# A change to a kernel

A Trainium2 kernel in raw Bass. Each change is traced through the code before it is run; then its result is given, and at the end why.

## The inputs

The reference program's inputs, by name, type and shape:

~~~text
L0_attn_x: float32 [32, 256, 128]
L0_attn_Wqkv: float32 [128, 384]
L0_attn_bqkv: float32 [384]
L0_attn_W1p: float32 [128, 64]
L0_attn_W2p: float32 [128, 64]
L0_attn_plucker_scale: float32 [16]
L0_attn_Wout: float32 [128, 128]
L0_attn_bout: float32 [128]
L0_ffn_weight_q: int8 [128, 128]
L0_ffn_weight_scale: float32 [128]
L0_ffn_bias: float32 [128]
L1_attn_Wc_down: float32 [128, 64]
L1_attn_Wq_up: float32 [64, 128]
L1_attn_Wkv_up: float32 [64, 16]
L1_attn_Wc_proj: float32 [128, 128]
L1_ffn_wqkv: float32 [2, 128, 1536]
L1_ffn_q_scale: float32 [2, 64]
L1_ffn_k_scale: float32 [2, 64]
L1_ffn_wo: float32 [2, 512, 128]
L1_ffn_ln_g: float32 [2, 128]
L1_ffn_ln_b: float32 [2, 128]
L1_ffn_w1: float32 [2, 128, 682]
L1_ffn_b1: float32 [2, 682]
L1_ffn_w2: float32 [2, 341, 128]
L1_ffn_b2: float32 [2, 128]
~~~

## The kernel

This version passes the check below. Parts that the changes do not touch are left out, as marked.

~~~python
from contextlib import ExitStack
import concourse.bass as bass
from concourse import mybir
P = 128
T = 256
NT = T // P
D = 128
H = 16
DH = D // H
R = 4
G = H // R
W = P // R
QC = 64
NC = T // QC
DEPTH = 4
QDEPTH = 6
# ... lines 17 to 22 stand in the diff
HL = H * NL
WH = 8
WD = 64
INNER = WH * WD
WIN = 64
NW = T // WIN
HP = WH // 2
HID = 341
# ... lines 31 to 41 left out
def build(nc, ins, out, NB, phases=("A", "B", "C0", "D0", "C1", "D1"), debug=None):
    ctx = ExitStack()
    with ctx:
        def sb(name, shape, dt=F32):
            return ctx.enter_context(nc.sbuf_tensor(name, shape, dt))
# ... lines 47 to 56 left out
        def S(name):
            name = goes_on.get(name, (name,))[0]
            if name not in sems:
                sems[name] = ctx.enter_context(nc.semaphore(name))
            return sems[name]
        def at(name, count):
            return count + goes_on.get(name, (name, 0))[1] * NB
        def seen(count):
            return not isinstance(count, int) or count > 0
        def carry(eng):
            eng.sem_inc(S("carried"), 1)
        def scratch(name):
            return nc.dram_tensor(name, (NB * T, D), F32, kind="Internal").ap()
# ... lines 70 to 74 left out
        nat = ctx.enter_context(nc.psum_tensor("nat", [P, 4, 512], F32))
        t_ps = ctx.enter_context(nc.psum_tensor("t_ps", [P, 2, 512], F32))
        bank6, bank7 = (ctx.enter_context(nc.psum_tensor(f"bank{k}", [P, 512], F32)) for k in (6, 7))
        bank4, bank5 = t_ps[:, 0], t_ps[:, 1]
# ... lines 79 to 100 left out
        mask_f = sb("mask_f", [P, W])
        wc_down = sb("wc_down", [P, 64])
        wq_up = sb("wq_up", [64, G, P])
        wk_up = sb("wk_up", [64, P])
        wv_up = sb("wv_up", [64, DH])
# ... lines 106 to 114 stand in the diff
        rstd = sb("rstd", [P, NT])
        xn = sb("xn", [P, DEPTH, NT, D])
# ... lines 117 to 134 stand in the diff
        kT = sb("kT", [P, QDEPTH, G, T])
        v_blk = sb("v_blk", [P, QDEPTH, NC, R, 2, W])
        negmax = sb("negmax", [P, R, 2, NC])
        negmax_T = sb("negmax_T", [P, W])
        pT = sb("pT", [P, 2, 2 * R * QC * (1 + 2 + 3 + 4)])
        part = sb("part", [P, 2 * T])
# ... lines 141 to 154 stand in the diff
        hy = sb("hy", [P, 2, NT, D])
        hT = sb("hT", [P, 2, T])
        sq = sb("sq", [P, 2, NT, INNER])
        rot = sb("rot", [P, NT, 2, INNER])
        rot2 = sb("rot2", [P, NT, 2, INNER])
        wss = sb("wss", [P, 2, NT * WH])
        q_rn = sb("q_rn", [P, 2, NT, WH])
        k_rn = sb("k_rn", [P, NT * WH])
        kn = sb("kn", [P, NT, INNER])
        wqT = sb("wqT", [P, 2, HP, T])
        wkT = sb("wkT", [P, 2, HP, T])
        wv = sb("wv", [P, 2, 3, WH, WD + 1])
        wnegmax = sb("wnegmax", [P, NT, 2, HP])
        wbias = sb("wbias", [P, NT, 2, HP])
        winv = sb("winv", [P, NT, 2, HP])
        wprobs = sb("wprobs", [P, NT, 2, HP, 2 * WIN])
# ... lines 171 to 181 stand in the diff
        drstd = sb("drstd", [P, NT])
        hn = sb("hn", [P, NT, D])
        hnT = sb("hnT", [P, 2, T])
        gel = sb("gel", [P, 3, T])
        hid = sb("hid", [P, 2, 3, T])
        x2t = sb("x2t", [P, 2, NT, D])
        hres = sb("hres", [P, 2, NT, D])
        hb = sb("hb", [P, NT, D])
# ... lines 190 to 200 stand in the diff
                    for layer, part in enumerate(parts):
                        i = g - SECOND * layer
                        if i >= -1:
                            part(i, seg, lambda s: 0 <= i - s < NB,
                                 lambda s: -LAG * layer <= i - s < NB - LAG * (1 - layer))
# ... lines 206 to 218 left out
        def sp_causal(sp, layer):
            base = layer * NB
            def load(i, n, m):
                if layer == 1:
                    sp.wait_ge(S("stored"), 16 * (i + 1))
# ... lines 224 to 231 left out
            def load_again(i, n, m):
# ... lines 233 to 235 left out
                if seen(n):
                    sp.wait_ge(S("xr"), 16 * n)
                    carry(sp)
                sp.dma_start(xr[:, m], tile_of(x_in if layer == 0 else x1_d, i)).then_inc(S("xr"), 16)
            def maxima_in(n, m):
                sp.wait_ge(S("ntr"), n + 1)
                carry(sp)
                for j in range(2):
                    for half in range(2):
                        rows = QC * j + W * half
                        to = qT[ONE:P:W, n % QDEPTH, 2 * j:2 * j + 2].rearrange("p k (c h w) -> p (k c) h w", c=NC, h=2)
                        sp.dma_start(to[:, :, half], negmax_T[rows:rows + W]).then_inc(S("neg"), 16)
            def xn_out(i, n, m):
                sp.wait_ge(S("xn"), n + 1)
                carry(sp)
                if seen(i):
                    sp.wait_ge(S("xn_stored"), 16 * i)
                    carry(sp)
                sp.dma_start(tile_of(xn_d, i), xn[:, m]).then_inc(S("xn_stored"), 16)
            def store(i, n, m):
                sp.wait_ge(S("added"), n + 1)
                carry(sp)
                if seen(n):
# ... lines 259 to 267 stand in the diff
                elif (layer, seg) == (0, 1):
                    if on(4):
                        load_again(*at_stage(4))
                elif (layer, seg) == (0, 2):
                    if on(-1):
                        load(*at_stage(-1))
                    if late(6):
                        store(*at_stage(6))
                elif (layer, seg) == (1, 0):
                    if on(5):
                        load_again(*at_stage(5))
                elif (layer, seg) == (1, 1):
                    if on(3):
                        maxima_in(*at_stage(3)[1:])
                elif (layer, seg) == (1, 2):
                    if on(-1):
                        load(*at_stage(-1))
                    if late(5):
                        store(*at_stage(5))
                elif (layer, seg) == (1, 3):
                    if on(0):
                        xn_out(*at_stage(0))
# ... lines 290 to 293 left out
        def load_shifted(sp, src, i, par, name):
            half = D // 2
            sp.dma_start(hs[:, par, :, 0:half], natural(src, i)[:, :, 0:half]).then_inc(S(name), 16)
            sp.dma_start(hs[1:P, par, 0, half:D], src[bass.ds(i * T, P - 1), half:D]).then_inc(S(name), 16)
            sp.dma_start(hs[:, par, 1, half:D], src[bass.ds(i * T + P - 1, P), half:D]).then_inc(S(name), 16)
        c_src, c_dst = (xn_d, h_d[1]), (h_d[0], h_d[2])
        d_src, d_dst = (h_d[0], h_d[2]), (h_d[1], out_d)
        def sp_window(sp, layer):
            base = layer * NB
            def step(i, par, on):
# ... lines 304 to 312 stand in the diff
                    load_shifted(sp, c_src[layer], i + 1, 1 - par, "c_hs")
                if last:
                    sp.wait_ge(S("c_added1"), at("c_added1", no + 1))
                    carry(sp)
                    if seen(16 * no):
                        sp.wait_ge(S("c_stored"), 16 * no)
# ... lines 319 to 326 stand in the diff
                        carry(sp)
                    sp.dma_start(hx[:, par], natural(c_src[layer], i)).then_inc(S("c_hx"), 16)
                    sp.wait_ge(S("c_v1"), at("c_v1", nf + 1))
                    sp.wait_ge(S("c_v0"), nf + 1)
                    carry(sp)
# ... lines 332 to 337 left out
                    sp.dma_start(wv[0:WIN, par, 2], wv[WIN:P, par, 0]).then_inc(S("c_vm"), 16)
                    sp.dma_start(wv[WIN:P, par, 2], wv[0:WIN, par, 1]).then_inc(S("c_vm"), 16)
            return step
        def sp_ffn(sp, layer):
            base = layer * NB
            def step(i, par, on):
                ahead, front, core, last = on
# ... lines 345 to 361 stand in the diff
                    sp.dma_start(hx[:, 1 - par], natural(d_src[layer], i - 1)).then_inc(S("d_hx"), 16)
                    if layer == 1:
# ... lines 364 to 369 stand in the diff
        def _(sp):
# ... lines 371 to 374 left out
            for dst, name in loads:
                sp.dma_start(dst[:], ins[name]).then_inc(S("consts"), 16)
            sp.dma_start(w_lines[:].rearrange("p a h c -> p (a h c)"), ins["w_lines"]).then_inc(S("consts"), 16)
            for dst, name in ((w_out, "w_out"), (b_vcol, "b_vcol"), (w_proj, "w_proj")):
                sp.dma_start(dst[:], ins[name]).then_inc(S("consts"), 16)
# ... lines 380 to 408 stand in the diff
            for k, name in enumerate(debug or []):
                src = {"x1": x1_d, "x2": x2_d, "xn": xn_d, "hA": h_d[0], "hD": h_d[1], "hA1": h_d[2]}[name]
                sp.dma_start(out[k], src).then_inc(S("out"), 16)
            if debug:
                sp.wait_ge(S("out"), 16 * len(debug))
        def pool_causal(pool, layer):
            base = layer * NB
            tt = nc.gpsimd.tensor_tensor
            def rstd_of(n, m):
                pool.wait_ge(S("vare"), n + 1)
                tt(rstd[:], vare[:], neg_half[:, 0:NT], ALU.pow).then_inc(S("rstd"), 1)
            def line_differences(n, m):
                pool.wait_ge(S("prod"), n + 1)
                if seen(n):
                    pool.wait_ge(S("ql"), n)
                tt(lines[:], prod[:, 0], prod[:, 1], ALU.subtract).then_inc(S("lines"), 1)
            def line_squares(n, m):
                pool.wait_ge(S("lines"), n + 1)
                if seen(n):
                    pool.wait_ge(S("lss_raw"), n)
                tt(lines2[:], lines[:], lines[:], ALU.mult).then_inc(S("lines2"), 1)
# ... lines 430 to 434 left out
            def key_lines(n, m):
                pool.wait_ge(S("ql"), n + 1)
                tt(lines_of(ka, m), lines_of(qa, m, True), j_coef[:], ALU.mult).then_inc(S("kl"), 1)
            def residual_a(n, m):
                pool.wait_ge(S("xr"), 16 * (n + 1))
                if seen(n - 3):
                    pool.wait_ge(S("stored"), 16 * (n - 3))
                tt(res[:, m], xr[:, m], bias1[:], ALU.add).then_inc(S("res_a"), 1)
            def residual_b(n, m):
                pool.wait_ge(S("ffn"), n + 1)
                pool.wait_ge(S("res_a"), n + 1)
                tt(res[:, m], res[:, m], ffn[:, m], ALU.add).then_inc(S("res_out"), 1)
            def step(i, seg, on, late):
                def do(what, s, *args):
                    if on(s):
                        what(*args, base + i - s, (base + i - s) % DEPTH)
                if (layer, seg) == (0, 0):
                    do(rstd_of, 0)
                    do(residual_b, 5)
                    do(line_norms, 2)
                elif (layer, seg) == (0, 3):
                    do(key_lines, 2)
                    do(residual_a, 4)
                    do(line_differences, 1)
# ... lines 459 to 464 stand in the diff
            tt = nc.gpsimd.tensor_tensor
            def step(i, par, on):
                if not on[1]:
                    return
                n = base + i
                def add_halves(t, a):
                    pool.wait_ge(S(f"c_rot{t}{a}"), n + 1)
                    tt(rot[:, t, a], rot[:, t, a], rot2[:, t, a], ALU.add).then_inc(S(f"c_rs{t}{a}"), 1)
                add_halves(1, 1)
                add_halves(0, 1)
                pool.wait_ge(S("c_ss"), at("c_ss", 2 * n + 1))
                tt(k_rn[:], wss[:, 1], neg_half[:, 0:NT * WH], ALU.pow).then_inc(S("c_krn"), 1)
                pool.wait_ge(S("c_krn"), n + 1)
                for t in range(NT):
                    pool.wait_ge(S(f"c_rs{t}1"), n + 1)
                    if seen(n):
                        pool.wait_ge(S("c_T11"), n)
                    tt(kn[:, t].rearrange("p (h d) -> p h d", h=WH), rot[:, t, 1].rearrange("p (h d) -> p h d", h=WH),
                       bc(k_rn[:, WH * t:WH * t + WH], WD), ALU.mult).then_inc(S("c_kn"), 1)
                add_halves(0, 0)
                add_halves(1, 0)
                pool.wait_ge(S("c_ss"), at("c_ss", 2 * n + 2))
                if seen(n - 1):
                    pool.wait_ge(S("c_exp1"), at("c_exp1", n - 1))
                tt(q_rn[:, par].rearrange("p t h -> p (t h)"), wss[:, 0], neg_half[:, 0:NT * WH],
                   ALU.pow).then_inc(S("c_rn"), 1)
            return step
        def pool_ffn(pool, layer):
            base = layer * NB
            tt = nc.gpsimd.tensor_tensor
            def step(i, par, on):
                ahead, front, core, last = on
                n, nf = base + i - 1, base + i
                if core:
                    pool.wait_ge(S("d_hx"), 16 * (n + 1))
# ... lines 500 to 510 stand in the diff
                            pool.wait_ge(S("d_x2"), 16 * i)
                        tt(hres[:, 1 - par], hb[:], x2t[:, 1 - par], ALU.add).then_inc(S("d_res"), 1)
                if ahead:
                    pool.wait_ge(S("d_vare"), at("d_vare", nf + 2))
                    if seen(nf + 1):
                        pool.wait_ge(S("d_hn"), at("d_hn", nf + 1))
                    tt(drstd[:], dvare[:], neg_half[:, 0:NT], ALU.pow).then_inc(S("d_rstd"), 1)
            return step
# ... lines 519 to 525 left out
        def _(pool):
            nc.gpsimd.memset(neg_half[:], -0.5).then_inc(S("setup"), 1)
            nc.gpsimd.memset(v_blk[:], 0.0).then_inc(S("setup"), 1)
            nc.gpsimd.memset(qa[:], 0.0).then_inc(S("setup"), 1)
            nc.gpsimd.memset(ka[:], 0.0).then_inc(S("setup"), 1)
# ... lines 531 to 535 left out
            nc.gpsimd.memset(ka[:].rearrange("p m t h w -> p (m t h) w")[:, :, ONE:ONE + 1], 1.0).then_inc(S("setup"), 1)
# ... lines 537 to 551 stand in the diff
            tr = nc.tensor.transpose
            def mask(tile, columns, which, r, j):
                rows = slice(QC * (r // 2), QC * (r // 2) + QC)
                mm(tile[QC * j:QC * j + QC, columns[0]:columns[1]].rearrange("p (k s) -> p k s", k=2)[:, :, columns[2]:columns[2] + QC],
# ... lines 556 to 672 left out
            def heads_T(tile, jg, n, m, out):
                for g in (2 * jg, 2 * jg + 1):
                    for t in range(NT):
                        c0 = T * (g % 2) + P * t
# ... lines 677 to 715 left out
            def step(i, seg, on, late):
# ... lines 717 to 779 left out
        gate_bank = [slot_bank[0][0], slot_bank[0][1], slot_bank[1][0]]
        unit_ps = [nat[:, 2 * t:2 * t + 2] for t in range(NT)]
        front_bank = (bank4, bank5, bank6, bank7)
        def head_out(t):
            return unit_ps[t][:, :, 0:HP * (WD + 1)].rearrange("p r (h d) -> p r h d", h=HP)
        def pe_window(pe, layer):
# ... lines 786 to 816 left out
            def values(t, n, par):
# ... lines 818 to 823 left out
                for r in range(2):
                    for hp in range(HP):
                        for j in range(2):
                            tokens = ((0, 0), (2, 1))[t][j]
                            last = mm(head_out(t)[WIN * j:WIN * j + WIN, r, hp], wpT[:, t, r, hp, WIN * j:WIN * j + WIN],
                                      wv[:, par, tokens, 2 * hp + r], start=True, stop=True, skip_group_check=True,
                                      tile_position=(0, WIN * j))
                last.then_inc(S(f"c_pv{t}"), 1)
            def out_T(t, n):
                pe.wait_ge(S(f"c_on{t}"), at(f"c_on{t}", n + 1))
                for hp in range(HP):
                    last = tr(unit_ps[t][:, 0, P * hp:P * hp + P], on[:, t, P * hp:P * hp + P], ident[:])
                last.then_inc(S(f"c_oT_ps{t}"), 1)
# ... lines 837 to 843 stand in the diff
                k = 2 * (1 - a) + t
                if a == 1 and t == 1:
                    pe.wait_ge(S("c_hT"), nf + 1)
# ... lines 847 to 857 stand in the diff
                    if a == 1:
# ... lines 859 to 866 left out
                    for hp in (2 * j, 2 * j + 1):
                        for t in range(NT):
                            c0 = T * (hp % 2) + P * t
                            heads = kn[:, t, P * hp:P * hp + P] if a else rot[:, t, 0, P * hp:P * hp + P]
                            last = tr(ps[:, c0:c0 + P], heads, ident[:])
                    last.then_inc(S(f"c_T{a}{j}"), 1)
            def hidden_T(nf, par):
# ... lines 874 to 879 stand in the diff
            def step(i, par, on):
# ... lines 881 to 917 left out
            return step
        def pe_ffn(pe, layer):
            base = layer * NB
            def step(i, par, on):
                ahead, front, core, last = on
# ... lines 923 to 935 stand in the diff
                        x = nc.tensor.transpose(bank5[:, P * t:P * t + P], hn[:, t], ident[:])
                    x.then_inc(S("d_xT"), 1)
                if core:
# ... lines 939 to 945 stand in the diff
                    pe.wait_ge(S("d_hid"), at("d_hid", no + 1))
                    if seen(no):
# ... lines 948 to 954 stand in the diff
        @block.tensor
        def _(pe):
            pe.wait_ge(S("consts_done"), 1)
# ... lines 958 to 974 stand in the diff
            def exponentials(u, n, m):
# ... lines 976 to 983 left out
            def part_out(n, m):
# ... lines 985 to 987 left out
                copy(part[:], bank6[:]).then_inc(S("part"), 1)
            def transposed_out(n, m):
# ... lines 990 to 992 left out
                copy(oT[:], bank6[:, 0:T]).then_inc(S("oT"), 1)
# ... lines 994 to 1012 left out
            def values_out(n, m):
# ... lines 1014 to 1016 left out
                for j in range(2):
# ... lines 1018 to 1020 left out
                    c0 = 0 if layer == 0 else T
# ... lines 1022 to 1038 left out
            def step(i, seg, on, late):
# ... lines 1040 to 1086 left out
        def act_window(act, layer):
            base = layer * NB
            copy = nc.scalar.copy
            def softmax(t, n, par):
                act.wait_ge(S(f"c_bias{t}"), at(f"c_bias{t}", n + 1))
                for r in range(2):
                    for hp in range(HP):
                        h = 2 * hp + r
                        last = nc.scalar.activation(wprobs[:, t, r, hp], unit_ps[t][:, r, P * hp:P * hp + P], ACT.Exp,
                                                    bias=wbias[:, t, r, hp:hp + 1], scale=q_rn[:, par, t, h:h + 1])
# ... lines 1097 to 1122 left out
            def step(i, par, on):
                ahead, front, core, last = on
                n, nf, no = base + i - 1, base + i, base + i - 2
                if front:
                    act.wait_ge(S("c_xT"), nf + 1)
                    copy(hT[:, par], front_bank[3][:, 0:T]).then_inc(S("c_hT"), 1)
                if last:
                    out_T(1, no)
                if front:
                    square(nf, 1, 1)
                    square(nf, 0, 1)
                if core:
                    softmax(0, n, 1 - par)
                if front:
                    square(nf, 1, 0)
                    square(nf, 0, 0)
                if core:
                    probs_out(0, n)
                    softmax(1, n, 1 - par)
                if front:
                    val_out(nf, 1, par)
                    val_out(nf, 0, par)
                if core:
                    probs_out(1, n)
                    out_T(0, n)
                if front:
                    heads_out(nf, 1, par)
                    heads_out(nf, 0, par)
            return step
        def act_ffn(act, layer):
            base = layer * NB
            def step(i, par, on):
                ahead, front, core, last = on
                n, nf, no = base + i - 1, base + i, base + i - 2
                if core:
                    if seen(n):
                        act.wait_ge(S("d_hid"), at("d_hid", n))
# ... lines 1160 to 1172 stand in the diff
                    if seen(16 * no):
                        act.wait_ge(S("d_stored"), at("d_stored", 16 * no))
                        carry(act)
                    act.dma_start(natural(d_dst[layer], i - 2), hres[:, par]).then_inc(S("d_stored"), 16)
            return step
# ... lines 1178 to 1192 stand in the diff
                    dve.wait_ge(S("ntr"), n)
                c, rp = query_unit(u)
# ... lines 1195 to 1261 left out
                v.tensor_scalar(xq[:, m], xround[:], -ROUND, 127.0, ALU.add, ALU.min).then_inc(S("xq"), 1)
# ... lines 1263 to 1303 left out
            def step(i, seg, on, late):
# ... lines 1305 to 1346 left out
                elif (layer, seg) == (1, 2):
                    do_late(add_out, 5)
                    do(negmax_of, 2, 3)
                    do(negmax_of, 2, 4)
# ... lines 1351 to 1356 stand in the diff
            v = nc.vector
            def rotate(nf, t, a):
                ps = front_bank[2 * (1 - a) + t]
                dve.wait_ge(S(f"c_sq{t}{a}"), nf + 1)
                if seen(nf):
                    if a == 0:
                        dve.wait_ge(S("c_T00"), nf)
                        dve.wait_ge(S("c_T01"), nf)
                    else:
# ... lines 1366 to 1377 stand in the diff
                dve.wait_ge(S(f"c_sq0{a}"), nf + 1)
# ... lines 1379 to 1384 left out
                v.tensor_reduce(wss[:, a], sq[:, a].rearrange("p t (h d) -> p (t h) d", h=WH), axis=AX,
                                op=ALU.add).then_inc(S("c_ss_raw"), 1)
                dve.wait_ge(S("c_ss_raw"), at("c_ss_raw", count + 1))
                v.tensor_scalar(wss[:, a], wss[:, a], LINE_EPS2, None, ALU.max).then_inc(S("c_ss"), 1)
            def negmax_of(t, n, par):
# ... lines 1390 to 1395 left out
                v.tensor_tensor(wbias[:, t], wnegmax[:, t], q_rn[:, par, t].rearrange("p (h r) -> p r h", r=2),
                                ALU.mult).then_inc(S(f"c_bias{t}"), 1)
            def divide(t, n):
                dve.wait_ge(S(f"c_pv{t}"), at(f"c_pv{t}", n + 1))
                v.reciprocal(winv[:, t], head_out(t)[:, :, :, WD]).then_inc(S(f"c_inv{t}"), 1)
# ... lines 1401 to 1411 left out
            def step(i, par, on):
                ahead, front, core, last = on
                n, nf, no = base + i - 1, base + i, base + i - 2
                if core:
                    negmax_of(0, n, 1 - par)
                if front:
                    rotate(nf, 1, 1)
                if last:
                    add_out(1, no, par)
                if front:
                    rotate(nf, 0, 1)
                    square_sums(nf, 1)
                if core:
                    negmax_of(1, n, 1 - par)
                if front:
                    rotate(nf, 0, 0)
                if core:
                    divide(0, n)
                if front:
                    rotate(nf, 1, 0)
                    square_sums(nf, 0)
                if core:
                    divide(1, n)
                    add_out(0, n, 1 - par)
            return step
        def dve_ffn(dve, layer):
            base = layer * NB
            v = nc.vector
            def step(i, par, on):
                ahead, front, core, last = on
                n, nf, no, cp = base + i - 1, base + i, base + i - 2, 1 - par
                na = base + i + 1
                if front:
# ... lines 1445 to 1450 left out
                    x.then_inc(S("d_hn"), 1)
                if ahead:
                    dve.wait_ge(S("d_hs"), 48 * (na + 1))
                    if seen(na):
                        dve.wait_ge(S("d_hn"), at("d_hn", na))
# ... lines 1456 to 1459 left out
                    dve.wait_ge(S("d_stats"), at("d_stats", na + 1))
# ... lines 1461 to 1464 left out
                    dve.wait_ge(S("d_mv"), at("d_mv", na + 1))
                    v.tensor_scalar(dvare[:], dmv[:, :, 1], LN_EPS, None, ALU.add).then_inc(S("d_vare"), 1)
                if core:
                    dve.wait_ge(S("d_a"), at("d_a", n + 1))
                    if seen(n - 1):
                        dve.wait_ge(S("d_y"), at("d_y", n - 1))
# ... lines 1471 to 1477 stand in the diff
                    dve.wait_ge(S("d_res"), at("d_res", no + 1))
                    v.tensor_tensor(hres[:, par].rearrange("p t d -> p (t d)"), bank4[:, 0:T],
                                    hres[:, par].rearrange("p t d -> p (t d)"), ALU.add).then_inc(S("d_added"), 1)
            return step
        @block.vector
        def _(dve):
# ... lines 1484 to 1503 left out
            v.tensor_scalar(wq_up[:], wq_up[:], DH ** -0.5, None, ALU.mult)
            v.tensor_tensor(bias1[:], bias1[:], bias0[:], ALU.add).then_inc(S("bias_dve"), 1)
            v.tensor_copy(b_vrow[:], b_vcol[:].broadcast_to([P, P])).then_inc(S("consts_done"), 1)
            dve.wait_ge(S("bias_dve"), 1)
            dve.wait_ge(S("bv_ps"), 1)
            for t in range(NT):
# ... lines 1510 to 1529 stand in the diff
    PI, PJ = [0, 0, 0, 1, 1, 2], [1, 2, 3, 2, 3, 3]
    w1p = np.asarray(i["L0_attn_W1p"]).reshape(D, H, 4)
    w2p = np.asarray(i["L0_attn_W2p"]).reshape(D, H, 4)
    wqkv = np.asarray(i["L0_attn_Wqkv"])
    rows = lambda a, n=P: np.ascontiguousarray(np.broadcast_to(np.asarray(a), (n,) + np.asarray(a).shape))
# ... lines 1535 to 1571 left out
    scale = ((np.arange(0, WD, 2) + 0.4 * WD) / (1.4 * WD))[None, :] ** ((pos - T // 2) / (WIN // 2))[:, None]
    cos, sin = np.cos(ang), np.sin(ang)
    both = lambda x, y: np.concatenate([x, y], axis=1)
    trig = np.stack([8.0 * both(cos * scale, cos * scale), 8.0 * both(-sin * scale, sin * scale),
# ... lines 1576 to 1579 left out
    a["wmask_f"] = np.tile(m, (2, 1)).astype(f)
    for l in range(2):
# ... lines 1582 to 1588 left out
        w2 = np.zeros((3, P, D), f)
        w2.reshape(-1, D)[0:HID] = g("w2")
        a[f"w2_{l}"] = w2.transpose(1, 0, 2)
        b1 = np.zeros((2, 3 * P), f)
        b1[:, 0:HID] = g("b1").reshape(2, HID)
        a[f"b1_{l}"] = b1.reshape(6, P).T
        a[f"b2_{l}"] = rows(np.tile(g("b2"), (NT, 1)))
        a[f"lgb_{l}"] = np.stack([g("ln_g"), g("ln_b")], axis=1)
    return {k: np.ascontiguousarray(x) for k, x in a.items()}
def kernel(**inputs):
# ... lines 1599 to 1604 left out
    ins = {k: nc.dram_tensor(f"in_{k}", a.shape, mybir.dt.from_np(a.dtype), kind="ExternalInput").ap()
# ... lines 1606 to 1610 left out
~~~

## The check

Each version is built for the chip and then run in the instruction-level simulator with its race detector on. The run must end, and the outputs must be finite and agree with the reference within bounds. A version can fail by a data race, a semaphore race, a deadlock, NaN or inf, wrong values, a read of memory that it has not written, or a refusal by the build. The simulator fills memory that was never written with NaN and refuses most reads of bytes that still belong to an earlier tile.

## Change 1, to the kernel above

~~~diff
--- before.py
+++ after.py
@@ -17,6 +17,9 @@
 LAG = 2
 SEGS = 4
 LATEST = 8
+NWEIGHTS = 18
+WEIGHTS_AT = 6
+PREPARE_AT = 20
 ONE = DH + 6
 HW = DH + 1
 NL = 6
@@ -106,9 +109,17 @@
         w_proj = sb("w_proj", [P, D])
         shared = ctx
         ctx = ExitStack()
+        qa = sb("qa", [P, DEPTH, NT, H, W])
+        ka = sb("ka", [P, DEPTH, NT, H, W])
+        ffn = sb("ffn", [P, DEPTH, NT, D])
+        xq = sb("xq", [P, DEPTH, NT, D], BF16)
+        xqT = sb("xqT", [P, DEPTH, T], BF16)
+        pl = sb("pl", [P, 2, 2, NT * H, 4])
+        prod = sb("prod", [P, 2, NT * H, NL])
+        lines = sb("lines", [P, NT * H, NL])
+        lines2 = sb("lines2", [P, NT * H, NL])
+        xround = sb("xround", [P, NT, D])
         xt = sb("xt", [P, DEPTH, NT, D])
-        xr = sb("xr", [P, DEPTH, NT, D])
-        res = sb("res", [P, DEPTH, NT, D])
         stats = sb("stats", [P, NT, 6])
         mv = sb("mv", [P, NT, 2])
         vare = sb("vare", [P, NT])
@@ -117,18 +128,8 @@
         amax = sb("amax", [P, NT])
         xscale = sb("xscale", [P, DEPTH, NT])
         xinv = sb("xinv", [P, NT])
-        xround = sb("xround", [P, NT, D])
-        xq = sb("xq", [P, DEPTH, NT, D], BF16)
-        ffn = sb("ffn", [P, DEPTH, NT, D])
         xnT = sb("xnT", [P, DEPTH, T])
-        xqT = sb("xqT", [P, DEPTH, T], BF16)
         latT = sb("latT", [64, DEPTH, T])
-        qa = sb("qa", [P, DEPTH, NT, H, W])
-        ka = sb("ka", [P, DEPTH, NT, H, W])
-        pl = sb("pl", [P, 2, 2, NT * H, 4])
-        prod = sb("prod", [P, 2, NT * H, NL])
-        lines = sb("lines", [P, NT * H, NL])
-        lines2 = sb("lines2", [P, NT * H, NL])
         lss = sb("lss", [P, NT * H])
         lrn = sb("lrn", [P, NT * H])
         qT = sb("qT", [P, QDEPTH, G, T])
@@ -141,14 +142,21 @@
         inv = sb("inv", [P, NT * 2 * R, 2])
         heads_out = sb("heads_out", [P, NT, D])
         oT = sb("oT", [P, T])
+        xr = sb("xr", [P, DEPTH, NT, D])
+        res = sb("res", [P, DEPTH, NT, D])
         ctx.close()
         ctx = shared
-        w3 = sb("w3", [P, 3 * INNER])
-        wo = sb("wo", [P, HP, D])
+        w3 = sb("w3", [P, 2, 3 * INNER])
+        wo = sb("wo", [P, 2, HP, D])
+        qk_sc = sb("qk_sc", [P, 2, NT, 4, WD])
+        w1 = sb("w1", [P, 2, 2 * HID])
+        w2 = sb("w2", [P, 2, 3, D])
+        b1 = sb("b1", [P, 2, 6])
+        b2 = sb("b2", [P, 2, NT, D])
+        lgb = sb("lgb", [P, 2, 2])
         trig_c = sb("trig_c", [P, NT, 4, WD])
-        trig = sb("trig", [P, NT, 4, WD])
-        qk_sc = sb("qk_sc", [P, NT, 4, WD])
         wmask_f = sb("wmask_f", [P, 2 * WIN])
+        trig = sb("trig", [P, 2, NT, 4, WD])
         wmask_bf = sb("wmask_bf", [P, 2, HP, 2 * WIN], BF16)
         hs = sb("hs", [P, 2, NT, D])
         hx = sb("hx", [P, 2, NT, D])
@@ -171,11 +179,6 @@
         wpT = sb("wpT", [P, NT, 2, HP, P])
         on = sb("on", [P, NT, INNER])
         woT = sb("woT", [P, NT, HP, P])
-        w1 = sb("w1", [P, 2 * HID])
-        w2 = sb("w2", [P, 3, D])
-        b1 = sb("b1", [P, 6])
-        b2 = sb("b2", [P, NT, D])
-        lgb = sb("lgb", [P, 2])
         dstats = sb("dstats", [P, NT, 6])
         dmv = sb("dmv", [P, NT, 2])
         dvare = sb("dvare", [P, NT])
@@ -190,11 +193,19 @@
         block = ctx.enter_context(nc.Block())
         def bc(ap, n):
             return ap.unsqueeze(len(ap.shape)).broadcast_to(list(ap.shape) + [n])
-        def pipeline(eng, step):
+        def local_pipeline(eng, local, gated, skip=()):
             def on(i):
                 return tuple(0 <= i + s < NB for s in (1, 0, -1, -2))
-            for i in range(-1, NB + 2):
-                step(i, i % 2, on(i))
+            parts = [local(eng, 0), gated(eng, 0), local(eng, 1), gated(eng, 1)]
+            order = [(0, i) for i in range(-1, NB - 1)]
+            for k in range(4):
+                behind = [(k + 1, -1), (k, NB - 1)] if eng is nc.sync else [(k, NB - 1), (k + 1, -1)]
+                behind += [(k, NB)]
+                behind += [(k + 1, 0), (k, NB + 1), (k + 1, 1)] if k % 2 == 0 and eng not in (nc.tensor, nc.scalar) else [(k, NB + 1), (k + 1, 0), (k + 1, 1)]
+                order += [x for x in behind if x[0] < 4] + [(k + 1, i) for i in range(2, NB - 1) if k < 3]
+            for k, i in order:
+                if (k, i) not in skip:
+                    parts[k](i, i % 2, on(i))
         def causal_pipeline(eng, parts):
             for g in range(-1, SECOND + NB + LATEST):
                 for seg in range(SEGS):
@@ -259,9 +270,28 @@
                     sp.wait_ge(S("stored"), 16 * n)
                     carry(sp)
                 sp.dma_start(tile_of(x1_d if layer_of(n) == 0 else x2_d, n % NB), res[:, m]).then_inc(S("stored"), 16)
+            weights = [(tile[:, k], ins[f"{name}_{k}"]) for k in range(2) for tile, name in
+                       ((w3, "w3"), (wo, "wo"), (qk_sc, "qk_sc"), (w1, "w1"), (w2, "w2"), (b1, "b1"), (b2, "b2"), (lgb, "lgb"))]
+            weights += [(trig_c[:], ins["trig_c"]), (wmask_f[:], ins["wmask_f"])]
+            assert len(weights) == NWEIGHTS
+            def later_weights(k):
+                if k == 0:
+                    sp.wait_ge(S("k_ps"), 2 * NB)
+                    sp.wait_ge(S("v_ps"), NB)
+                    sp.wait_ge(S("res_out"), NB)
+                for dst, src in weights[2 * k:2 * k + 2]:
+                    sp.dma_start(dst, src).then_inc(S("w_consts"), 16)
+            def first_hidden():
+                sp.wait_ge(S("w_zeros"), 1)
+                sp_window(sp, 0)(-1, 1, (True, False, False, False))
             def step(i, seg, on, late):
                 def at_stage(s):
                     return i - s, base + i - s, (base + i - s) % DEPTH
+                if (layer, seg) == (1, 3):
+                    if 0 <= i - WEIGHTS_AT < (NWEIGHTS + 1) // 2:
+                        later_weights(i - WEIGHTS_AT)
+                    if i == PREPARE_AT + HP + 1:
+                        first_hidden()
                 if (layer, seg) == (0, 0):
                     if on(4):
                         maxima_in(*at_stage(4)[1:])
@@ -304,9 +334,17 @@
                 ahead, front, core, last = on
                 nf, no, na = base + i, base + i - 2, base + i + 1
                 if ahead:
-                    if seen(na - 1):
-                        sp.wait_ge(S("c_xT"), na - 1)
-                        carry(sp)
+                    if layer == 0:
+                        sp.wait_ge(S("xn_stored"), 16 * (na + 1))
+                        if i + 1 >= 2:
+                            sp.wait_ge(S("c_xT"), na - 1)
+                    else:
+                        sp.wait_ge(S("d_stored"), at("d_stored", 16 * (i + 2)))
+                        if i + 1 < 2:
+                            sp.wait_ge(S("d_hn"), at("d_hn", NB - 1 + i + 1))
+                        else:
+                            sp.wait_ge(S("c_xT"), na - 1)
+                    carry(sp)
                     if seen(48 * na):
                         sp.wait_ge(S("c_hs"), 48 * na)
                         carry(sp)
@@ -319,8 +357,11 @@
                         carry(sp)
                     sp.dma_start(natural(c_dst[layer], i - 2), hy[:, par]).then_inc(S("c_stored"), 16)
                 if front:
-                    if seen(nf - 1):
+                    if i >= 2:
                         sp.wait_ge(S("c_added1"), at("c_added1", nf - 1))
+                        carry(sp)
+                    elif layer == 1:
+                        sp.wait_ge(S("d_res"), at("d_res", NB - 1 + i))
                         carry(sp)
                     if seen(16 * nf):
                         sp.wait_ge(S("c_hx"), 16 * nf)
@@ -345,17 +386,22 @@
                 n, nf, no = base + i - 1, base + i, base + i - 2
                 na = base + i + 1
                 if ahead:
-                    if seen(na - 1):
+                    sp.wait_ge(S("c_stored"), 16 * (na + 1))
+                    if i + 1 < 2:
+                        sp.wait_ge(S("c_xT"), NB * (layer + 1) - 1 + i + 1)
+                    else:
                         sp.wait_ge(S("d_hn"), at("d_hn", na - 1))
-                        carry(sp)
+                    carry(sp)
                     if seen(48 * na):
                         sp.wait_ge(S("d_hs"), 48 * na)
                         carry(sp)
                     load_shifted(sp, d_src[layer], i + 1, 1 - par, "d_hs")
                 if core:
-                    if seen(n - 1):
+                    if i - 1 < 2:
+                        sp.wait_ge(S("c_added1"), at("c_added1", NB * (layer + 1) - 1 + i - 1))
+                    else:
                         sp.wait_ge(S("d_res"), at("d_res", n - 1))
-                        carry(sp)
+                    carry(sp)
                     if seen(16 * n):
                         sp.wait_ge(S("d_hx"), 16 * n)
                         carry(sp)
@@ -364,6 +410,7 @@
                         if seen(16 * (i - 1)):
                             sp.wait_ge(S("d_x2"), 16 * (i - 1))
                             carry(sp)
+                        sp.wait_ge(S("stored"), 16 * (NB + i))
                         sp.dma_start(x2t[:, 1 - par], natural(x2_d, i - 1)).then_inc(S("d_x2"), 16)
             return step
         @block.sync
@@ -380,29 +427,8 @@
             assert len(loads) + 1 + 3 == NCONST
             sp.wait_ge(S("setup"), NSETUP)
             causal_pipeline(sp, [sp_causal(sp, layer) for layer in range(2)])
-            sp.wait_ge(S("xn_stored"), 16 * NB)
-            if seen(16 * NB * len([p for p in phases if p in "AB"])):
-                sp.wait_ge(S("stored"), 16 * NB * len([p for p in phases if p in "AB"]))
-                carry(sp)
-            for layer in range(2):
-                if f"C{layer}" not in phases:
-                    continue
-                if layer == 1:
-                    sp.wait_ge(S("d_stored"), at("d_stored", 16 * NB))
-                w_loads = [(w3, "w3"), (wo, "wo"), (qk_sc, "qk_sc"), (w1, "w1"), (w2, "w2"), (b1, "b1"), (b2, "b2"),
-                           (lgb, "lgb")]
-                for dst, name in w_loads:
-                    sp.dma_start(dst[:], ins[f"{name}_{layer}"]).then_inc(S("w_consts"), 16)
-                if layer == 0:
-                    sp.dma_start(trig_c[:], ins["trig_c"]).then_inc(S("w_consts"), 16)
-                    sp.dma_start(wmask_f[:], ins["wmask_f"]).then_inc(S("w_consts"), 16)
-                    sp.sem_inc(S("room"), 1)
-                    sp.wait_ge(S("w_zeros"), 2)
-                pipeline(sp, sp_window(sp, layer))
-                sp.wait_ge(S("c_stored"), 16 * NB * (layer + 1))
-                if f"D{layer}" not in phases:
-                    continue
-                pipeline(sp, sp_ffn(sp, layer))
+            sp.wait_ge(S("w_zeros"), 2)
+            local_pipeline(sp, sp_window, sp_ffn, skip=[(0, -1)])
             if seen(16 * NB * len([p for p in phases if p[0] == "D"])):
                 sp.wait_ge(S("d_stored"), at("d_stored", 16 * NB * len([p for p in phases if p[0] == "D"])))
                 carry(sp)
@@ -459,6 +485,10 @@
                     do(line_squares, 1)
                 elif (layer, seg) == (1, 0):
                     do(rstd_of, 0)
+                elif (layer, seg) == (1, 3):
+                    if i == PREPARE_AT:
+                        pool.wait_ge(S("w_consts"), 16 * NWEIGHTS)
+                        nc.gpsimd.memset(hs[:], 0.0).then_inc(S("w_zeros"), 1)
             return step
         def pool_window(pool, layer):
             base = layer * NB
@@ -500,11 +530,11 @@
                     if seen(16 * (n - 1)):
                         pool.wait_ge(S("d_stored"), at("d_stored", 16 * (n - 1)))
                     if layer == 0:
-                        tt(hres[:, 1 - par], hx[:, 1 - par], b2[:], ALU.add).then_inc(S("d_res"), 1)
+                        tt(hres[:, 1 - par], hx[:, 1 - par], b2[:, layer], ALU.add).then_inc(S("d_res"), 1)
                     else:
                         if seen(n):
                             pool.wait_ge(S("d_res"), at("d_res", n))
-                        tt(hb[:], hx[:, 1 - par], b2[:], ALU.add).then_inc(S("d_hb"), 1)
+                        tt(hb[:], hx[:, 1 - par], b2[:, layer], ALU.add).then_inc(S("d_hb"), 1)
                         if seen(i if not isinstance(i, int) else i):
                             pool.wait_ge(S("d_hb"), i if not isinstance(i, int) else i)
                         if seen(16 * i):
@@ -537,15 +567,9 @@
             pool.wait_ge(S("setup"), NSETUP)
             pool.wait_ge(S("consts_done"), 1)
             causal_pipeline(pool, [pool_causal(pool, layer) for layer in range(2)])
-            for layer in range(2):
-                if f"C{layer}" in phases:
-                    if layer == 0:
-                        pool.wait_ge(S("room"), 1)
-                        nc.gpsimd.memset(wv[:], 1.0).then_inc(S("w_zeros"), 1)
-                        nc.gpsimd.memset(hs[:], 0.0).then_inc(S("w_zeros"), 1)
-                    pipeline(pool, pool_window(pool, layer))
-                if f"D{layer}" in phases:
-                    pipeline(pool, pool_ffn(pool, layer))
+            pool.wait_ge(S("added"), 2 * NB)
+            nc.gpsimd.memset(wv[:, :, :, :, WD:WD + 1], 1.0).then_inc(S("w_zeros"), 1)
+            local_pipeline(pool, pool_window, pool_ffn)
         mm = nc.tensor.matmul
         def pe_causal(pe, layer):
             base = layer * NB
@@ -837,7 +861,7 @@
             def project(t, n):
                 pe.wait_ge(S(f"c_oT{t}"), at(f"c_oT{t}", n + 1))
                 for hp in range(HP):
-                    last = mm(unit_ps[t][:, 1, 0:D], woT[:, t, hp], wo[:, hp],
+                    last = mm(unit_ps[t][:, 1, 0:D], woT[:, t, hp], wo[:, layer, hp],
                               start=(hp == 0), stop=(hp == HP - 1), skip_group_check=True)
                 last.then_inc(S(f"c_y{t}"), 1)
             def qk(nf, t, a, par):
@@ -847,11 +871,11 @@
                 free = f"c_qT{k}" if k < 2 else f"c_kT{k - 2}"
                 if seen(nf):
                     pe.wait_ge(S(free), nf)
-                mm(front_bank[k][:], hT[:, par, P * t:P * t + P], w3[:, INNER * a:INNER * a + INNER],
+                mm(front_bank[k][:], hT[:, par, P * t:P * t + P], w3[:, layer, INNER * a:INNER * a + INNER],
                    start=True, stop=True).then_inc(S(f"c_qk{t}{a}"), 1)
             def val(nf, t, par):
                 pe.wait_ge(S(f"c_rot{t}1"), nf + 1)
-                mm(front_bank[t][:], hT[:, par, P * t:P * t + P], w3[:, 2 * INNER:3 * INNER],
+                mm(front_bank[t][:], hT[:, par, P * t:P * t + P], w3[:, layer, 2 * INNER:3 * INNER],
                    start=True, stop=True).then_inc(S(f"c_v{t}_ps"), 1)
             def heads_T(nf, a):
                 for j in range(2):
@@ -874,6 +898,8 @@
                 pe.wait_ge(S("c_hs"), 48 * (nf + 1))
                 if seen(nf):
                     pe.wait_ge(S("c_kT1"), nf)
+                if nf == NB:
+                    pe.wait_ge(S("d_added"), at("d_added", NB))
                 for t in range(NT):
                     last = tr(front_bank[3][:, P * t:P * t + P], hs[:, par, t], ident[:])
                 last.then_inc(S("c_xT"), 1)
@@ -923,13 +949,17 @@
                 n, nf, no, cp = base + i - 1, base + i, base + i - 2, 1 - par
                 if core:
                     pe.wait_ge(S("d_hnT"), at("d_hnT", n + 1))
+                    if n == base:
+                        pe.wait_ge(S("c_added1"), at("c_added1", NB * (layer + 1)))
                     if seen(n):
                         pe.wait_ge(S("d_gel2"), n)
                     for c, (c0, m) in enumerate(HCH):
-                        mm(gate_bank[c][0:m, 0:T], w1[:, HID + c0:HID + c0 + m],
+                        mm(gate_bank[c][0:m, 0:T], w1[:, layer, HID + c0:HID + c0 + m],
                            hnT[:, cp], start=True, stop=True, skip_group_check=True).then_inc(S(f"d_g{c}"), 1)
                 if front:
                     pe.wait_ge(S("d_hn"), at("d_hn", nf + 1))
+                    if nf == base:
+                        pe.wait_ge(S("c_qT1"), NB * (layer + 1))
                     if seen(nf):
                         pe.wait_ge(S("d_hnT"), at("d_hnT", nf))
                     for t in range(NT):
@@ -939,7 +969,7 @@
                     if seen(n):
                         pe.wait_ge(S("d_hid"), at("d_hid", n))
                     for c, (c0, m) in enumerate(HCH):
-                        a = mm((bank6, bank7)[c // 2][0:m, T * (c % 2):T * (c % 2) + T], w1[:, c0:c0 + m],
+                        a = mm((bank6, bank7)[c // 2][0:m, T * (c % 2):T * (c % 2) + T], w1[:, layer, c0:c0 + m],
                                hnT[:, cp], start=True, stop=True, skip_group_check=True)
                     a.then_inc(S("d_a"), 1)
                 if last:
@@ -948,7 +978,7 @@
                         pe.wait_ge(S("d_added"), at("d_added", no))
                     for t in range(NT):
                         for c, (c0, m) in enumerate(HCH):
-                            y = mm(bank4[:, D * t:D * t + D], hid[0:m, par, c, P * t:P * t + P], w2[0:m, c],
+                            y = mm(bank4[:, D * t:D * t + D], hid[0:m, par, c, P * t:P * t + P], w2[0:m, layer, c],
                                    start=(c == 0), stop=(c == 2), skip_group_check=True)
                     y.then_inc(S("d_y"), 1)
             return step
@@ -958,17 +988,10 @@
             mm(bank6[:, 0:D], b_vrow[:], w_out[:], start=True, stop=True).then_inc(S("bv_ps"), 1)
             pe.wait_ge(S("setup_dve"), 1)
             causal_pipeline(pe, [pe_causal(pe, layer) for layer in range(2)])
-            for layer in range(2):
-                if f"C{layer}" in phases:
-                    if layer == 0:
-                        pe.wait_ge(S("added"), 2 * NB)
-                    else:
-                        pe.wait_ge(S("d_added"), at("d_added", NB))
-                    pe.wait_ge(S("w_ready"), layer + 1)
-                    pipeline(pe, pe_window(pe, layer))
-                if f"D{layer}" in phases:
-                    pe.wait_ge(S("c_added1"), at("c_added1", NB * (layer + 1)))
-                    pipeline(pe, pe_ffn(pe, layer))
+            pe.wait_ge(S("added"), 2 * NB)
+            pe.wait_ge(S("w_ready"), 1)
+            pe.wait_ge(S("w_zeros"), 2)
+            local_pipeline(pe, pe_window, pe_ffn)
         def act_causal(act, layer):
             base = layer * NB
             copy = nc.scalar.copy
@@ -1160,13 +1183,13 @@
                     for c, (c0, m) in enumerate(HCH):
                         act.wait_ge(S(f"d_g{c}"), n + 1)
                         nc.scalar.activation(gel[0:m, c], gate_bank[c][0:m, 0:T],
-                                             ACT.Gelu, bias=b1[0:m, 3 + c:4 + c]).then_inc(S(f"d_gel{c}"), 1)
+                                             ACT.Gelu, bias=b1[0:m, layer, 3 + c:4 + c]).then_inc(S(f"d_gel{c}"), 1)
                 if front:
                     act.wait_ge(S("d_xT"), at("d_xT", nf + 1))
                     if seen(nf - 1):
                         act.wait_ge(S("d_a"), at("d_a", nf - 1))
-                    nc.scalar.activation(hnT[:, par], bank5[:, 0:T], ACT.Identity, bias=lgb[:, 1:2],
-                                         scale=lgb[:, 0:1]).then_inc(S("d_hnT"), 1)
+                    nc.scalar.activation(hnT[:, par], bank5[:, 0:T], ACT.Identity, bias=lgb[:, layer, 1:2],
+                                         scale=lgb[:, layer, 0:1]).then_inc(S("d_hnT"), 1)
                 if last:
                     act.wait_ge(S("d_added"), at("d_added", no + 1))
                     carry(act)
@@ -1178,15 +1201,21 @@
         @block.scalar
         def _(act):
             causal_pipeline(act, [act_causal(act, layer) for layer in range(2)])
-            for layer in range(2):
-                if f"C{layer}" in phases:
-                    pipeline(act, act_window(act, layer))
-                if f"D{layer}" in phases:
-                    act.wait_ge(S("w_ready"), layer + 1)
-                    pipeline(act, act_ffn(act, layer))
+            local_pipeline(act, act_window, act_ffn)
         def dve_causal(dve, layer):
             base = layer * NB
             v = nc.vector
+            def prepare(hp):
+                if hp == 0:
+                    dve.wait_ge(S("w_consts"), 16 * NWEIGHTS)
+                if hp < HP:
+                    v.tensor_copy(wmask_bf[:, 1, hp], wmask_f[:])
+                    v.tensor_copy(wmask_bf[:, 0, hp, 0:WIN], wmask_f[:, WIN:2 * WIN])
+                    v.memset(wmask_bf[:, 0, hp, WIN:2 * WIN], -1e30)
+                else:
+                    for k in range(2):
+                        last = v.tensor_tensor(trig[:, k], trig_c[:], qk_sc[:, k], ALU.mult)
+                    last.then_inc(S("w_ready"), 1)
             def negmax_of(u, n, m):
                 dve.wait_ge(S("nat"), 8 * n + u + 1)
                 if u == 0 and seen(n):
@@ -1351,6 +1380,8 @@
                 elif (layer, seg) == (1, 3):
                     do(norm_b, 0)
                     do(negmax_of, 2, 5)
+                    if 0 <= i - PREPARE_AT <= HP:
+                        prepare(i - PREPARE_AT)
             return step
         def dve_window(dve, layer):
             base = layer * NB
@@ -1366,12 +1397,12 @@
                         dve.wait_ge(S("c_kn"), at("c_kn", 2 * nf))
                 v.tensor_tensor(rot[:, t, a].rearrange("p (h d) -> p h d", h=WH),
                                 ps[:].rearrange("p (h d) -> p h d", h=WH),
-                                trig[:, t, 2 * a].unsqueeze(1).broadcast_to([P, WH, WD]), ALU.mult)
+                                trig[:, layer, t, 2 * a].unsqueeze(1).broadcast_to([P, WH, WD]), ALU.mult)
                 half = WD // 2
                 swapped = bass.AP(ps[:].tensor, ps[:, half:].offset,
                                   [list(ps[:].ap[0]), [WD, WH], [-half, 2], [1, half]])
                 v.tensor_tensor(rot2[:, t, a].rearrange("p (h s d) -> p h s d", h=WH, s=2), swapped,
-                                trig[:, t, 2 * a + 1].rearrange("p (s d) -> p s d", s=2).unsqueeze(1)
+                                trig[:, layer, t, 2 * a + 1].rearrange("p (s d) -> p s d", s=2).unsqueeze(1)
                                 .broadcast_to([P, WH, 2, half]), ALU.mult).then_inc(S(f"c_rot{t}{a}"), 1)
             def square_sums(nf, a):
                 count = 2 * nf + 1 - a
@@ -1471,7 +1502,7 @@
                     for c, (c0, m) in enumerate(HCH):
                         dve.wait_ge(S(f"d_gel{c}"), n + 1)
                         x = v.scalar_tensor_tensor(hid[0:m, cp, c], (bank6, bank7)[c // 2][0:m, T * (c % 2):T * (c % 2) + T],
-                                                   b1[0:m, c:c + 1], gel[0:m, c], ALU.add, ALU.mult)
+                                                   b1[0:m, layer, c:c + 1], gel[0:m, c], ALU.add, ALU.mult)
                     x.then_inc(S("d_hid"), 1)
                 if last:
                     dve.wait_ge(S("d_y"), at("d_y", no + 1))
@@ -1510,20 +1541,7 @@
                 last = v.tensor_tensor(bias1[:, t], bank6[:, 0:D], bias1[:, t], ALU.add)
             last.then_inc(S("setup_dve"), 1)
             causal_pipeline(dve, [dve_causal(dve, layer) for layer in range(2)])
-            for layer in range(2):
-                if f"C{layer}" in phases:
-                    if seen(16 * (10 if layer == 0 else 18)):
-                        dve.wait_ge(S("w_consts"), 16 * (10 if layer == 0 else 18))
-                    if layer == 0:
-                        for hp in range(HP):
-                            v.tensor_copy(wmask_bf[:, 1, hp], wmask_f[:])
-                            v.tensor_copy(wmask_bf[:, 0, hp, 0:WIN], wmask_f[:, WIN:2 * WIN])
-                            v.memset(wmask_bf[:, 0, hp, WIN:2 * WIN], -1e30)
-                    v.tensor_tensor(trig[:], trig_c[:], qk_sc[:], ALU.mult).then_inc(S("w_ready"), 1)
-                    dve.wait_ge(S("w_ready"), layer + 1)
-                    pipeline(dve, dve_window(dve, layer))
-                if f"D{layer}" in phases:
-                    pipeline(dve, dve_ffn(dve, layer))
+            local_pipeline(dve, dve_window, dve_ffn)
 def laid_out(i):
     import numpy as np
     f = np.float32
~~~

### Trace

1. The hunks, in order.
- Constants NWEIGHTS=18, WEIGHTS_AT=6 and PREPARE_AT=20 are added.
- The phase-local SBUF list is reordered: `qa`, `ka`, `ffn` and the line buffers come first, `xr` and `res` last.
- `w3`, `wo`, `qk_sc`, `w1`, `w2`, `b1`, `b2`, `lgb` and `trig` gain a layer axis and open the window region.
- `pipeline` becomes `local_pipeline`, which interleaves the ends of the four local parts.
- SP gets `later_weights` and `first_hidden` inside causal layer 1.
- The SP window and ffn steps get waits on `xn_stored`, `d_stored`, `c_stored`, `c_xT`, `d_hn`, `c_added1`, `d_res` and `stored`.
- The SP main part loses its waits on full `xn_stored` and `stored`, along with its weight loads and `room`.
- Pool clears `hs` at i=20 and sets the ones column of `wv` after `added`.
- PE indexes weights by layer and gains boundary waits on `d_added`, `c_added1` and `c_qT1`.
- ACT loses `w_ready`. DVE runs `prepare` at i=20..24.

2. Weight indices. `range(2)` times 8 tiles plus 2 gives 18. `(18+1)//2` = 9 calls at i=6..14, and the last takes `weights[16:18]`. Both waiters want 16*18=288, the full total, so no intermediate DMA count matters. This closes.

3. Early weight writes against causal layer 0. Bytes per partition of the causal list: `qa` 0..16384, `ka` ..32768, `ffn` ..36864, `xq` ..38912, `xqT` ..40960, `pl` ..43008, `prod` ..44544, `lines` and `lines2` ..46080, `xround` ..47104. In the window list the weights through `wmask_f` end at 33680, `trig` at 37776, `wmask_bf` at 39824 and `hs` at 41872. Everything written early therefore falls on the layer 0 buffers. `later_weights(0)` waits `k_ps` 2*NB, `v_ps` NB and `res_out` NB. `res_out` covers the readers of `ffn`, and the producers of `ffn` read `xqT`. The `k_ps` increments are in left-out lines. With two halves per tile, 2*NB is layer 0's end, and nothing printed contradicts that.

4. Do `hs`, `trig` and the masks get written before their reads? Pool waits 288 and clears `hs`, giving `w_zeros`=1. SP `first_hidden` waits 1, then `xn_stored` >= 16, and loads tile 0 into par 0. Step (0,-1) is skipped later only for SP. DVE no longer waits `w_ready` itself, but `rotate` waits `c_sq`, which follows `c_qk` from PE, and PE waited `w_ready` 1. ACT's reads of `b1` and `lgb` follow `d_g` and `d_xT` the same way. Pool waited for the weights before reading `b2`. These close.

5. `wv` now receives ones only in column WD. Columns 0..WD of slots 0 and 1 come from the value copies. Slot 2 is filled by the two `c_vm` DMAs over both partition halves, ones column included. All of `wv` that `values` reads is written.

6. Pipeline joins. At k=0 SP runs (1,-1), (0,NB-1), (0,NB), (1,0), (0,NB+1), (1,1). (1,-1) waits `c_stored` 16 and `c_xT` NB-1, both produced by window step NB-2 or earlier. (1,0) waits `c_xT` NB, which PE gives in (0,NB-1). PE keeps (0,NB+1) before (1,0), while DVE and Pool reverse them. DVE (1,0) needs only hidden tiles and `d_rstd`, which Pool makes in (1,-1). No cycle appears. At k=1 all engines except SP finish (1,NB+1) first, and PE's `d_added` wait at nf=NB is met by it.

7. PSUM. bank5 at the first D step waits `c_qT1` NB*(layer+1), the last copy of the window front. The gate banks wait `c_added1`. bank6 and bank7 were emptied earlier in ACT's order. These close.

8. The removed block held `sp.wait_ge(S("xn_stored"), 16 * NB)` and the full `stored` wait. What did they protect in SBUF? The last `store` DMAs read `res`. Its new place, after `xr`, is about 187136..191232, while the window list ends near 148144. No window buffer reaches it, so this one closes by placement.

9. The last `xn_out` DMA reads `xn`. Is `xn` also out of reach? Causal: `xt` ends at 51200, then `stats`, `mv`, `vare` and `rstd` take 80 bytes, so `xn` lies at about 51280..55376. Window: `hs` ends at 41872, `hx` 43920, `hy` 45968, `hT` 48016, and `sq` is 48016..56208. The two overlap. For even NB, tile 2*NB-1 has slot 3, about 54352..55376, and `sq[:, 1, 1]` is 54160..56208. For odd NB it has slot 1, under `sq[:, 1, 0]`. Padding of a few dozen bytes changes neither.

10. Does anything order that DMA before the first `square(0, 1, 1)`? `xn_out(i)` waits only `16 * i`, so at most 16*(NB-1). The window's `xn_stored` wait is 16*(na+1) and reaches 16*NB only at i=NB-2. Tile 0's hidden load was issued at i=25 of causal layer 1 behind a wait of 16. ACT's first square follows `c_qk11`, then `c_hT`, then `c_xT`. PE behind that waited `added` 2*NB, `w_ready` 1, `w_zeros` 2 and `c_hs` 48. None includes the completion of the last `xn_out`.

11. Could SP's later DMAs imply it? The last `xr` load, which leads to `added`, is issued after `xn_out`. The Trainium skill's DMA page states that completion is not FIFO per issuing engine and that only the full semaphore count shows a DMA is done. Issue order therefore gives nothing. In the DVE norm, a left-out wait on `xn_stored` serves slot reuse. A slot-reuse wait for `xn` would need a tile after 2*NB-1, and causal has none.

12. Weighing. Weights, joins, PSUM and `wv` hold on the printed lines. The remaining fault is ACT writing `sq` over `xn` while the last `xn_out` may still read it, now that the full `xn_stored` wait is gone. In time the DMA is probably long finished, so values would likely be right. A detector that follows semaphores should still report the unordered pair at the first window tile. The forecast is a data race, with some doubt for the left-out lines.

Verdict before the run: it fails with a data race (chance of passing: 36 in 100).

### Result

The version passed the check. It also gave the right result on a Trainium2 chip.

## Why change 1 passed

A near version failed with a data race:

~~~text
RaceCondition: Single-core race (core 0)
WRITE(rot) without proper synchronization with prior op READ(res) that updates stored to 1024, but this WRITE only waited on stored >= 1008. The prior op is SDMA packets on HWDGE queue of SP (qSPDynamicHW) engines 0,1,2,3,4,5,6,7,8,9,10,11,12,13,14,15 (#519 on engine 0).
Prior Instruction I-1642 :  SP DMACopy out=[dt.float32@x2_d_set+1015808:[[128, 128], [16384, 2], [1, 128]]] in=[dt.float32@res_set+768:[[1024, 128], [128, 2], [1, 128]]] queue=qSPDynamicHW mode=Copy oob_is_err=True cce_op=AluOpType.bypass single_packet=False ant_dge_precooked=True  update:S[stored]+=16
[cut]
~~~

From that version to this one:

~~~diff
--- before.py
+++ after.py
@@ -121,6 +121,4 @@
         xround = sb("xround", [P, NT, D])
         xt = sb("xt", [P, DEPTH, NT, D])
-        xr = sb("xr", [P, DEPTH, NT, D])
-        res = sb("res", [P, DEPTH, NT, D])
         stats = sb("stats", [P, NT, 6])
         mv = sb("mv", [P, NT, 2])
@@ -145,4 +143,6 @@
         heads_out = sb("heads_out", [P, NT, D])
         oT = sb("oT", [P, T])
+        xr = sb("xr", [P, DEPTH, NT, D])
+        res = sb("res", [P, DEPTH, NT, D])
         ctx.close()
         ctx = shared
@@ -202,5 +202,5 @@
                 behind = [(k + 1, -1), (k, NB - 1)] if eng is nc.sync else [(k, NB - 1), (k + 1, -1)]
                 behind += [(k, NB)]
-                behind += [(k + 1, 0), (k, NB + 1), (k + 1, 1)] if k % 2 == 0 else [(k, NB + 1), (k + 1, 0), (k + 1, 1)]
+                behind += [(k + 1, 0), (k, NB + 1), (k + 1, 1)] if k % 2 == 0 and eng not in (nc.tensor, nc.scalar) else [(k, NB + 1), (k + 1, 0), (k + 1, 1)]
                 order += [x for x in behind if x[0] < 4] + [(k + 1, i) for i in range(2, NB - 1) if k < 3]
             for k, i in order:
~~~

The riskiest change is removing `sp.wait_ge(S("stored"), 16 * NB * ...)` before window tiles overwrite causal ones. The near version shows the cost. With `res` directly after `xt` and `xr`, it lies at about 55296..59392. Slot 3, the message's `res_set+768`, is 58368..59392, inside `rot[:, 0, 1]` (58256..60304). The last store raises `stored` to 1024, and `rot`'s writer was ordered only after 1008. Here `res = sb("res", ...)` follows `oT` and `xr`, at 187136..191232, above the window list's end at about 148128.

The last `xn_out` does read bytes under `sq`, but it is ordered. SP later issues the `xr` load of tile 63. Pool runs `residual_a` only in layer 0, so for this tile it is the layer 1 `add_out` on DVE, whose body is left out, that likely waits for the full `xr` count; its `added` then leads to PE's wait before window work. Both DMAs likely use 16 engines: the message's matching `tile_of` store has 128 outermost and names engines 0 to 15. The Trainium skill's DMA page says a completed later descriptor in one engine's queue guarantees that earlier ones finished reading. The deciding rules are that page's read order and the code's placement. The last `res` store has no such later DMA awaited before `rot`. That the checker uses this same rule for `xn` is likely; the message does not name that pair.

The trace in hindsight. The forecast was wrong. Step 11 failed: "Issue order therefore gives nothing." It applied the page's warning about a k = 1 DMA after a k = 16 one without comparing engine counts, and without separating reads from writes. `xn_out` only needs its SBUF read finished. The page's section on two DMAs through one engine gives that once the later `xr` load, spread over the same 16 engines, has its full count. Its issue at layer 1 i=36, against i=31 for `xn_out`, was printed; the wait on `xr` behind `added` in layer 1 was not. Step 10 listed `added` 2*NB, and step 11 named the `xr` load that leads to it but drew no ordering from it. Step 6 also misstates the join at k=1: every engine, SP included, runs (1,NB+1) after (2,-1) and before (2,0). Its conclusion still holds if the first layer 1 hidden tile is transposed in (2,0), a call that is left out.

Step 12 inherits the error. Step 8 was right and closes the very pair of the near version's message. Its window end of 148144 recounts to 148128, which changes nothing. The overlap in step 9 recounts correctly; with 1024 = 16*2*NB, NB is 32, so the even case applies.

To carry over. When a removed wait leaves a DMA's SBUF source to be overwritten, check whether a later DMA on the same queue, using the same engines, is awaited in full before the overwrite. If none is, as for a last store, check that the source tile's bytes lie outside the new tiles.
